# Three attention stages and two top-two expert mixtures over eight images

A Trainium2 kernel in raw Bass, and a series of changes to it. Each change is traced through the code, then its result is given.

The kernel runs a first attention stage over pairs of images, a second attention stage, an expert mixture, a third attention stage (`block4`) and a second expert mixture, each with its own instruction stream per engine. In `block4` the tensor engine projects values for eight images into PSUM banks 4 to 7 and then works through 32 groups of two heads: `scores`, `transposed` and `values`, with `out_transposed` and `final` once per image. The scalar engine copies scores out in `rounded`, takes exponentials and copies the transposed probabilities from bank `TB` to `pT3`; the vector engine centres, normalises, gathers and adds into `t`. `s3`, `p3` and `pT3` have two slots chosen by `g % 2`. Counting semaphores in `m3` order the engines' work on the groups, and `images` runs the first and last image unrolled around a `Fori` loop.

## The inputs

The reference program's inputs, by name, type and shape:

~~~text
x: float32 [8, 128, 16, 16]
L0_conv_Wq: float32 [16, 128]
L0_conv_bq: float32 [16]
L0_conv_Wk: float32 [16, 128]
L0_conv_bk: float32 [16]
L0_conv_Wv: float32 [128, 128]
L0_conv_bv: float32 [128]
L0_conv_gamma: float32 [1]
L0_conv_Wf: float32 [128, 128]
L0_conv_bn_w: float32 [128]
L0_conv_bn_b: float32 [128]
L0_conv_bn_mean: float32 [128]
L0_conv_bn_var: float32 [128]
L1_conv_Wq: float32 [64, 128]
L1_conv_bq: float32 [64]
L1_conv_Wk: float32 [64, 128]
L1_conv_bk: float32 [64]
L1_conv_Wv: float32 [128, 128]
L1_conv_bv: float32 [128]
L1_conv_Ws: float32 [16, 128]
L1_conv_bs: float32 [16]
L1_conv_We: float32 [16, 128]
L1_conv_be: float32 [16]
L2_attn_Wq: float32 [128, 128]
L2_attn_bq: float32 [128]
L2_attn_Wk: float32 [128, 128]
L2_attn_bk: float32 [128]
L2_attn_Wv: float32 [128, 128]
L2_attn_bv: float32 [128]
L2_attn_Wo: float32 [128, 128]
L2_attn_bo: float32 [128]
L2_ffn_gate_w: float32 [128, 8]
L2_ffn_gate_b: float32 [8]
L2_ffn_w1: float32 [8, 128, 512]
L2_ffn_b1: float32 [8, 512]
L2_ffn_w2: float32 [8, 512, 128]
L2_ffn_b2: float32 [8, 128]
L3_attn_Wq: float32 [128, 128]
L3_attn_Wkv: float32 [128, 256]
L3_attn_Wo: float32 [128, 128]
L3_attn_bo: float32 [128]
L3_ffn_router_w: float32 [128, 8]
L3_ffn_w1: float32 [8, 128, 256]
L3_ffn_w2: float32 [8, 256, 128]
L3_ffn_w3: float32 [8, 128, 256]
~~~

## The kernel

This version passes the check below. Parts that the changes do not touch are left out, as marked.

~~~python
from contextlib import ExitStack
import numpy as np
import concourse.bass as bass
from concourse import mybir
F32 = mybir.dt.float32
F32R = mybir.dt.float32r
BF16 = mybir.dt.bfloat16
ALU = mybir.AluOpType
ACT = mybir.ActivationFunctionType
AX = mybir.AxisListType
P = 128
B = 8
N = 256
S = N // P
T = B * N
H, DH = 8, 16
KD = 16
QK1 = 64
E = 8
TOPK = 2
F2 = 512
F3 = 256
CH = 512
NCH = T // CH
BLK = B * P
FREE_W = 2
FREE_ACC = 2
FREE_H = 3
FREE_Y = NCH + 1
BN_EPS = 1e-5
LN_EPS = 1e-5
PACK = [
# ... lines 33 to 41 left out
AT = {}
# ... lines 43 to 46 left out
NPACK = _at
class Chain:
# ... lines 49 to 54 left out
    def wait(self):
        if self.base is None:
            self.engine.wait_ge(self.sem, self.total + self.n)
        else:
            self.engine.wait_ge(self.sem, self.base + self.n)
    def loop(self, i, per):
        self.total += self.n
        self.base, self.n, self.per = i * per + self.total, 0, per
    def end(self, times):
        assert self.n == self.per, (self.n, self.per)
        self.total += times * self.per
        self.base, self.n = None, 0
def build(nc, a, out):
    ctx = ExitStack()
    with ctx:
        def sb(name, shape, dt=F32):
            return ctx.enter_context(nc.sbuf_tensor(name, shape, dt))
        def sem(name):
            return ctx.enter_context(nc.semaphore(name))
        ps = ctx.enter_context(nc.psum_tensor("ps", [P, 8, CH], F32))
        def psb(bank):
            return ps[:, bank, :].bitcast(BF16)
        w = sb("w", [P, NPACK])
        def wc(name, lo=0, hi=None, rows=P):
            x, y = AT[name]
            return w[0:rows, x + lo:(y if hi is None else x + hi)]
        ident = wc("ident")
        identb = sb("identb", [P, P], BF16)
        t = sb("t", [P, S, B, P])
        halfs = sb("halfs", [P, B])
        mu = sb("mu", [P, B])
        var = sb("var", [P, B])
        rstd = sb("rstd", [P, B])
        xc = sb("xc", [P, B, P])
        sq = sb("sq", [P, B, P])
        lnT = sb("lnT", [P, BLK])
        xH = sb("xH", [P, T], F32R)
        xL = sb("xL", [P, T], F32R)
        acc = sb("acc", [P, T])
        gd = nc.dram_tensor("gates_scratch", [2, E, T], F32, kind="Internal").ap()
        wb2 = sb("wb2", [P, B, 3 * P])
        bb2 = sb("bb2", [P, B, 3 * P])
        rtmp = sb("rtmp", [P, B, P])
        room = ExitStack()
        def own(name, shape, dt=F32):
            return room.enter_context(nc.sbuf_tensor(name, shape, dt))
# ... lines 101 to 123 left out
        aT1 = own("aT1", [KD, 2, P])
        names = ("xs qkp qk0 vtp vt0 ep nm ex an atp at0a at0v fp x1 prp pr kep ke z ez vd e1p nm1 ex1 a1 "
                 "a1p aT1 tp tdone").split()
        m = {n: sem("l01_" + n) for n in names}
        block = room.enter_context(nc.Block())
        chv, chp = Chain(None, dve_s), Chain(None, pool_s)
        @block.sync
        def _(sp):
            sp.dma_start(w[:], a["pack"]).then_inc(s_w, 16)
            with sp.Fori(0, 4) as j:
                sp.wait_ge(m["fp"], j + 1)
                sp.dma_start(xs[:].rearrange("c (b n) -> c b n", b=2),
                             a["x"][bass.ds(2 * j, 2)].rearrange("b c n -> c b n")).then_inc(m["xs"], 16)
        @block.gpsimd
        def _(pool):
            chp.engine = pool
            chp.done(pool.memset(halfs[:], -0.5))
            pool.wait_ge(s_w, 16)
            chp.done(pool.tensor_scalar(bn_s[:], wc("bn_var"), BN_EPS, None, ALU.add))
            chp.wait()
            chp.done(pool.tensor_tensor(bn_inv[:], bn_s[:], halfs[:, 0:1], ALU.pow))
            chp.wait()
            pool.tensor_tensor(bn_s[:], wc("bn_w"), bn_inv[:], ALU.mult).then_inc(s_set_p, 1)
            for dst, plain, turned in ((wb2, "Wqkv2", "Wqk2r"), (bb2, "bqkv2", "bqk2r")):
                for i, (c_, s_) in enumerate((("cosq", "sinq"), ("cosk", "sink"))):
                    def heads(name):
                        return wc(name, i * P, (i + 1) * P).rearrange("p (h d) -> p h d", h=H)[:, None].to_broadcast([P, B, H, DH])
                    def angle(name):
                        return wc(name).rearrange("p (b d) -> p b d", b=B)[:, :, None].to_broadcast([P, B, H, DH])
                    o = dst[:, :, i * P:(i + 1) * P].rearrange("p b (h d) -> p b h d", h=H)
                    r = rtmp[:].rearrange("p b (h d) -> p b h d", h=H)
                    chp.done(pool.tensor_tensor(o, heads(plain), angle(c_), ALU.mult))
                    chp.done(pool.tensor_tensor(r, heads(turned), angle(s_), ALU.mult))
                    chp.wait()
                    chp.done(pool.tensor_tensor(o, o, r, ALU.add))
                    chp.wait()
                chp.done(pool.tensor_copy(dst[:, :, 2 * P:], wc(plain, 2 * P, 3 * P)[:, None].to_broadcast([P, B, P])))
            chp.wait()
            pool.memset(acc[:], 0.0).then_inc(s_rot, 1)
        @block.tensor
        def _(pe):
# ... lines 165 to 167 left out
            pe.wait_ge(s_set_v, 2)
            pe.sem_inc(m["fp"], 1)
            with pe.Fori(0, 4) as j:
                pe.wait_ge(m["xs"], 16 * j + 16)
# ... lines 172 to 192 left out
                for b in range(2):
# ... lines 194 to 196 left out
                    f = pe.matmul(o, vT0[:, 2 * b + 1, :], AT0[:, 2 * b + 1, :], start=False, stop=True)
                f.then_inc(m["fp"], 1)
                pe.wait_ge(m["x1"], j + 1)
                for i in range(4):
# ... lines 201 to 215 left out
                for i in range(4):
                    o = ps[:, 0, i * P:(i + 1) * P]
                    pe.matmul(o, x1[:, i * P:(i + 1) * P], ident, start=True, stop=False)
                    f = pe.matmul(o, ke1[:, i * P:(i + 1) * P], aT1[:, i // 2, :], start=False, stop=True)
                f.then_inc(m["tp"], 1)
                pe.wait_ge(m["tdone"], j + 1)
        @block.scalar
        def _(act):
            act.wait_ge(s_set_v, 3)
            act.preload_act_table(ACT.Exp)
            with act.Fori(0, 4) as j:
                act.wait_ge(m["vtp"], j + 1)
                act.activation(vT0[:], ps[:, 2, :].rearrange("p (a b) -> p a b", a=4), ACT.Copy).then_inc(m["vt0"], 1)
                act.wait_ge(m["nm"], j + 1)
                for i in range(4):
                    act.activation(A0[:, i, :], ps[:, 3 + i // 2, (i % 2) * N:(i % 2 + 1) * N], ACT.Exp,
                                   bias=nm0[:, i:i + 1], accum_out=sm0[:, i:i + 1]).then_inc(m["ex"], 1)
                act.wait_ge(m["atp"], 2 * j + 1)
                act.activation(AT0[:, 0:2, :], ps[:, 5, :].rearrange("p (a b) -> p a b", a=2), ACT.Copy).then_inc(m["at0a"], 1)
                act.wait_ge(m["fp"], j + 2)
                act.activation(x1[:], ps[:, 0, :], ACT.Relu, bias=bn_t[:], scale=bn_s[:]).then_inc(m["x1"], 1)
                act.wait_ge(m["kep"], j + 1)
                act.activation(ke1[:], ps[0:KD, 5, :], ACT.Identity, bias=wc("be1", rows=KD)).then_inc(m["ke"], 1)
                act.wait_ge(m["z"], j + 1)
                act.activation(g1[:], g1[:], ACT.Exp, scale=-1.0 / QK1).then_inc(m["ez"], 1)
                act.wait_ge(m["nm1"], j + 1)
                for b in range(2):
                    act.activation(a1[:, b, :], ps[:, 6, b * KD:(b + 1) * KD], ACT.Exp, bias=nm1[:, b:b + 1],
                                   accum_out=sm1[:, b:b + 1]).then_inc(m["ex1"], 1)
        @block.vector
        def _(dve):
            chv.engine = dve
            dve.wait_ge(s_w, 16)
            dve.tensor_copy(identb[:], ident).then_inc(s_id, 1)
            dve.wait_ge(s_set_pe, 1)
            dve.tensor_scalar(gM[:], ps[:, 0, 0:P], wc("gamma"), None, ALU.mult).then_inc(s_set_v, 1)
# ... lines 252 to 255 left out
            with dve.Fori(0, 4) as j:
# ... lines 257 to 289 left out
                dve.tensor_copy(aT1[:], ps[0:KD, 7, 0:2 * P].rearrange("p (b c) -> p b c", b=2)).then_inc(m["aT1"], 1)
                dve.wait_ge(m["tp"], j + 1)
                dve.tensor_copy(t[:, :, bass.ds(2 * j, 2), :].rearrange("p s b c -> p b s c"),
                                ps[:, 0, :].rearrange("p (b s c) -> p b s c", b=2, s=2)).then_inc(m["tdone"], 1)
# ... lines 294 to 318 left out
        def ln_pool(pool, n):
            pool.wait_ge(ln["var"], n + 1)
            pool.tensor_tensor(rstd[:], var[:], halfs[:], ALU.pow).then_inc(ln["rst"], 1)
        m2 = {n: sem("at2_" + n) for n in "ltp lt qp qkv ep e on otp ot op done tbo".split()}
        block2 = room.enter_context(nc.Block())
        @block2.gpsimd
        def _(pool):
            chp.engine = pool
            pool.wait_ge(s_rot, 1)
            for s in range(S):
                ln_pool(pool, s)
                pool.wait_ge(ln["nrm"], s + 1)
                ts = t[:, s]
                pool.tensor_tensor(ts, ts, wc("bo2")[:, None].to_broadcast([P, B, P]), ALU.add).then_inc(m2["tbo"], 1)
        @block2.scalar
        def _(act):
            act.preload_act_table(ACT.Exp)
            for s in range(S):
                ln_scalar(act, s)
                act.wait_ge(m2["ltp"], s + 1)
                act.activation(lnT[:], ps[:, 0:2, :].rearrange("p a b -> p (a b)"), ACT.Copy).then_inc(m2["lt"], 1)
                act.wait_ge(m2["ep"], s + 1)
                act.activation(sc2[:], sc2[:], ACT.Exp).then_inc(m2["e"], 1)
                act.wait_ge(m2["otp"], s + 1)
                act.activation(oT2[:], ps[:, 0:2, :].rearrange("p a b -> p (a b)"), ACT.Copy).then_inc(m2["ot"], 1)
        @block2.tensor
        def _(pe):
            for s in range(S):
                pe.wait_ge(ln["nrm"], s + 1)
                for b in range(B):
                    e = pe.transpose(ps[:, b // 4, (b % 4) * P:(b % 4 + 1) * P], xc[:, b, :], ident)
                e.then_inc(m2["ltp"], 1)
                pe.wait_ge(m2["lt"], s + 1)
                pe.wait_ge(s_rot, 1)
                for g in range(2):
                    pe.wait_ge(m2["qkv"], 2 * s + g)
                    for b in range(4):
                        i = 4 * g + b
                        e = pe.matmul(ps[:, 4 + b, 0:3 * P], lnT[:, i * P:(i + 1) * P], wb2[:, i, :], start=True, stop=True)
                    e.then_inc(m2["qp"], 1)
                pe.wait_ge(m2["on"], s + 1)
                for b in range(B):
                    e = pe.transpose(ps[:, b // 4, (b % 4) * P:(b % 4 + 1) * P], o2[:, b, :], ident)
                e.then_inc(m2["otp"], 1)
                pe.wait_ge(m2["ot"], s + 1)
                for b in range(B):
                    e = pe.matmul(ps[:, 2 + b // 4, (b % 4) * P:(b % 4 + 1) * P], oT2[:, b * P:(b + 1) * P], wc("Wo2"),
                                  start=True, stop=True)
                e.then_inc(m2["op"], 1)
                pe.wait_ge(m2["done"], s + 1)
        @block2.vector
        def _(dve):
            chv.engine = dve
            for s in range(S):
                ln_vector(dve, chv, s, s)
                for g in range(2):
                    dve.wait_ge(m2["qp"], 2 * s + g + 1)
                    dve.tensor_tensor(qkv[:, 4 * g:4 * g + 4, :], ps[:, 4:8, 0:3 * P], bb2[:, 4 * g:4 * g + 4, :],
                                      ALU.add).then_inc(m2["qkv"], 1)
                dve.wait_ge(m2["qkv"], 2 * s + 2)
                for b in range(B):
                    chv.done(dve.tensor_tensor(prod[:], qkv[:, :, P:2 * P], qkv[:, b, 0:P][:, None].to_broadcast([P, B, P]), ALU.mult))
                    chv.wait()
                    chv.done(dve.tensor_reduce(sc2[:, b], prod[:].rearrange("p c (h d) -> p c h d", h=H), AX.X, ALU.add))
                    chv.wait()
                chv.done(dve.tensor_reduce(mx2[:], sc2[:].rearrange("p b c h -> p b h c"), AX.X, ALU.max))
                chv.wait()
                dve.tensor_tensor(sc2[:], sc2[:], mx2[:, :, None].to_broadcast([P, B, B, H]), ALU.subtract).then_inc(m2["ep"], 1)
                dve.wait_ge(m2["e"], s + 1)
                chv.done(dve.tensor_reduce(mx2[:], sc2[:].rearrange("p b c h -> p b h c"), AX.X, ALU.add))
                chv.wait()
                chv.done(dve.reciprocal(mx2[:], mx2[:]))
                for b in range(B):
                    chv.done(dve.tensor_tensor(prod[:].rearrange("p c (h d) -> p c h d", h=H),
                                               qkv[:, :, 2 * P:3 * P].rearrange("p c (h d) -> p c h d", h=H),
                                               sc2[:, b][:, :, :, None].to_broadcast([P, B, H, DH]), ALU.mult))
                    chv.wait()
                    chv.done(dve.tensor_reduce(o2[:, b], prod[:].rearrange("p c e -> p e c"), AX.X, ALU.add))
                    chv.wait()
                dve.tensor_tensor(o2[:].rearrange("p b (h d) -> p b h d", h=H), o2[:].rearrange("p b (h d) -> p b h d", h=H),
                                  mx2[:][:, :, :, None].to_broadcast([P, B, H, DH]), ALU.mult).then_inc(m2["on"], 1)
                dve.wait_ge(m2["op"], s + 1)
                dve.wait_ge(m2["tbo"], s + 1)
                ts = t[:, s]
                dve.tensor_tensor(ts, ts, ps[:, 2:4, :].rearrange("p a (b c) -> p (a b) c", c=P), ALU.add).then_inc(m2["done"], 1)
# ... lines 404 to 406 left out
        def experts(layer, w_in, n_up, hid, gate_w, gate_b):
            hc = hid // P
            wcols = (n_up + 1) * hid
            n_bias = hc + 1 if layer == 0 else 0
            room.close()
            lg = own(f"lg_{layer}", [P, B, E])
# ... lines 413 to 421 left out
            G = own(f"G_{layer}", [P, 2, T])
# ... lines 423 to 433 left out
            zw = [[sem(f"ex{layer}_w{p}"), sem(f"ex{layer}_g{p}")] for p in range(2)]
            fin = {n: sem(f"fin{layer}_" + n) for n in "tp done st".split()}
            gi = layer * S
            blk = room.enter_context(nc.Block())
            lnn = {0: 2, 1: 6}[layer]
            @blk.sync
            def _(sp):
                for s in range(S):
                    sp.wait_ge(gs["gT"], s + 1 + gi)
                    sp.dma_start(gd[layer].rearrange("e (b s n) -> e b s n", b=B, s=S)[:, :, s, :],
                                 gT[:].rearrange("e (b n) -> e b n", b=B)).then_inc(gs["st"], 16)
                    sp.wait_ge(gs["st"], 16 * (s + 1 + gi))
                with sp.Fori(0, E // 2) as j:
                    for p in range(2):
                        e = 2 * j + p
                        sp.wait_ge(z["split"], e + 1)
                        sp.dma_start(wraw[:, p, :], w_in[bass.ds(e, 1)].rearrange("e p n -> p (e n)")).then_inc(zw[p][0], 16)
                        sp.wait_ge(z["yg"], NCH * e + 1)
                        sp.dma_start(G[:, p, :], gd[layer][bass.ds(e, 1), :].to_broadcast([P, T])).then_inc(zw[p][1], 16)
                if layer == 1:
                    for c in range(NCH):
                        sp.wait_ge(fin["done"], c + 1)
                        sp.dma_start(out.rearrange("b c n -> c b n")[:, 2 * c:2 * c + 2, :],
                                     acc[:, c * CH:(c + 1) * CH].rearrange("c (b n) -> c b n", b=2)).then_inc(fin["st"], 16)
                    sp.wait_ge(fin["st"], 16 * NCH)
            @blk.gpsimd
            def _(pool):
                chp.engine = pool
                for s in range(S):
                    ln_pool(pool, s + lnn)
                if layer == 1:
                    chp.done(pool.memset(acc[:], 0.0))
                    chp.wait()
                pool.sem_inc(z["split"], FREE_W)
                pool.sem_inc(z["acc"], FREE_ACC)
                def lower(j, p):
                    pool.wait_ge(z["wH"], 2 * j + p + 1)
                    pool.tensor_tensor(wL[:, p, 0:wcols], wraw[:, p, 0:wcols], wH[:, p, 0:wcols].bitcast(F32), ALU.subtract).then_inc(z["split"], 1)
                lower(0, 0)
                for j, k, last in rounds(pool):
                    if k == 1:
                        lower(j, 1)
                    if k == NCH + 1 and not last:
                        lower(j + 1, 0)
                    c = k % NCH
                    pool.wait_ge(z["yg"], 2 * NCH * j + k + 1 + FREE_Y)
                    pool.tensor_tensor(acc[:, c * CH:(c + 1) * CH], acc[:, c * CH:(c + 1) * CH], yg[:, k % 2, :], ALU.add).then_inc(z["acc"], 1)
            @blk.scalar
            def _(act):
                act.preload_act_table(ACT.Exp)
                for s in range(S):
                    ln_scalar(act, s + lnn)
                    act.wait_ge(gs["ltp"], s + 1 + gi)
                    act.activation(lnT[:], ps[:, 0:2, :].rearrange("p a b -> p (a b)"), ACT.Copy).then_inc(gs["lt"], 1)
                    act.wait_ge(gs["ep"], s + 1 + gi)
                    act.activation(pg[:], lg[:], ACT.Exp).then_inc(gs["e"], 1)
                act.preload_act_table(ACT.Gelu if layer == 0 else ACT.Silu)
                for j, k, last in rounds(act):
                    item = 2 * NCH * j + k
                    act.wait_ge(z["hl"], 2 * (item - 1) + FREE_H)
                    for h in range(hc):
                        act.wait_ge(z["hp"], item * hc + h + 1)
                        if layer == 0:
                            act.activation(hraw[:, k % 2, h, :], ps[:, h, :], ACT.Gelu,
                                           bias=bias[:, k // NCH, h:h + 1]).then_inc(z["act"], 1)
                        else:
                            act.activation(hraw[:, k % 2, h, :], ps[:, 2 * h, :], ACT.Silu).then_inc(z["act"], 1)
            @blk.tensor
            def _(pe):
# ... lines 503 to 518 left out
                def up(j, k):
# ... lines 520 to 523 left out
                    for h in range(hc):
                        if not (isinstance(item, int) and item == 0):
                            pe.wait_ge(z["act"] if layer == 0 else z["hm"], (item - 1) * hc + h + 1)
                        for u in range(n_up):
                            at = u * hid + h * P
# ... lines 529 to 544 left out
                up(0, 0)
                for j, k, last in rounds(pe):
                    if not (last and k == 2 * NCH - 1):
                        up(j, k + 1)
                    down(j, k)
                if layer == 0:
                    pe.wait_ge(z["acc"], E * NCH + FREE_ACC)
                    for s in range(S):
                        for b in range(B):
                            x = pe.transpose(ps[:, 2 * s + b // 4, (b % 4) * P:(b % 4 + 1) * P],
                                             acc[:, (b * S + s) * P:(b * S + s + 1) * P], ident)
                        x.then_inc(fin["tp"], 1)
                else:
                    pe.wait_ge(z["yg"], E * NCH + FREE_Y)
                    for c in range(NCH):
                        for i in range(4):
                            x = pe.transpose(ps[:, c, i * P:(i + 1) * P], t[:, i % 2, 2 * c + i // 2, :], ident)
                        x.then_inc(fin["tp"], 1)
            @blk.vector
            def _(dve):
                chv.engine = dve
                for s in range(S):
# ... lines 567 to 573 left out
                    if gate_b is None:
                        chv.done(dve.tensor_copy(lg[:], ps[:, 2, 0:B * E].rearrange("p (b e) -> p b e", b=B)))
                    else:
                        chv.done(dve.tensor_tensor(lg[:], ps[:, 2, 0:B * E].rearrange("p (b e) -> p b e", b=B),
                                                   wc(gate_b)[:, None].to_broadcast([P, B, E]), ALU.add))
# ... lines 579 to 601 left out
                    if layer == 0:
                        k.then_inc(gs["g"], 1)
                    else:
                        chv.done(k)
                        chv.wait()
# ... lines 607 to 623 left out
                def gated(j, k):
# ... lines 625 to 630 left out
                    if layer == 0:
                        dve.scalar_tensor_tensor(yg[:, k % 2, :], ps[:, 4 + k % 2, :], bias[:, p, hc:hc + 1],
                                                 gsl, ALU.add, ALU.mult).then_inc(z["yg"], 1)
                    else:
                        dve.tensor_tensor(yg[:, k % 2, :], ps[:, 4 + k % 2, :], gsl, ALU.mult).then_inc(z["yg"], 1)
                upper(0, 0)
                for j, k, last in rounds(dve):
                    item = 2 * NCH * j + k
                    if layer == 1:
# ... lines 640 to 642 left out
                    for g in range(2):
                        dve.wait_ge(z["act"] if layer == 0 else z["hm"], item * hc + (g + 1) * half)
                        if g == 0:
                            dve.wait_ge(z["yp"], item - 1 + FREE_Y)
# ... lines 647 to 652 left out
                    if k == 1:
                        upper(j, 1)
                    if k == NCH + 1 and not last:
                        upper(j + 1, 0)
                    if k == 2 * NCH - 1:
                        gated(j, k)
                if layer == 0:
                    for s in range(S):
                        dve.wait_ge(fin["tp"], s + 1)
                        dve.tensor_tensor(t[:, s], t[:, s], ps[:, 2 * s:2 * s + 2, :].rearrange("p a (b c) -> p (a b) c", c=P), ALU.add).then_inc(fin["done"], 1)
                    dve.wait_ge(fin["done"], S)
                else:
                    dve.wait_ge(z["acc"], E * NCH + FREE_ACC)
                    for c in range(NCH):
                        dve.wait_ge(fin["tp"], c + 1)
                        dve.tensor_tensor(acc[:, c * CH:(c + 1) * CH], acc[:, c * CH:(c + 1) * CH], ps[:, c, :], ALU.add).then_inc(fin["done"], 1)
        experts(0, a["ex2"], 1, F2, "gate2", "gateb2")
        room.close()
        wq3H, wq3L = own("wq3H", [P, 2 * P], F32R), own("wq3L", [P, 2 * P], F32R)
        wk3H, wk3L = own("wk3H", [P, 2 * P], F32R), own("wk3L", [P, 2 * P], F32R)
        wv3H, wv3L = own("wv3H", [P, P], F32R), own("wv3L", [P, P], F32R)
        wo3 = own("wo3", [P, 3, P], BF16)
        wtmp = own("wtmp", [P, P])
        q3H, q3L = own("q3H", [P, 2, N], F32R), own("q3L", [P, 2, N], F32R)
        k3H, k3S = own("k3H", [P, 2, N], F32R), own("k3S", [P, 2, N], F32R)
        v3r = own("v3r", [P, 2, S, P])
        vp3 = own("vp3", [P, B, S, H, 3, DH], BF16)
        mx3 = own("mx3", [P, H // 2, 2 * S])
        sm3 = own("sm3", [P, H // 2, 2 * S])
        smb3 = own("smb3", [P, H // 2, 2 * S], BF16)
        s3 = own("s3", [P, 2, 2 * S, N], BF16)
        p3 = own("p3", [P, 2, 2 * S, N], BF16)
        pT3 = own("pT3", [P, 2, 2, S, N], BF16)
        o3b = own("o3b", [P, S, P], BF16)
        oT3 = own("oT3", [P, N], BF16)
        m3 = {n: sem("at3_" + n) for n in
              "wl wo ltp lt xl vp vb vr v2 v qkp kh ks sp sb sub ex p tp pt op o otp ot fp done tbo".split()}
        block4 = room.enter_context(nc.Block())
        QKB, TB, SB, OB = 0, 1, 2, 6
        def images(engine, step):
            for g in range(4):
                step(0, g, True, False)
            with engine.Fori(1, B - 1) as b:
                for g in range(4):
                    step(b, g, False, False)
            for g in range(4):
                step(B - 1, g, False, True)
        def ahead(b, g, n):
            return (b, g + n) if g + n < 4 else (b + 1, g + n - 4)
        def by_head(x):
            return x.rearrange("p s (h d) -> p s h d", h=H)
        @block4.gpsimd
        def _(pool):
            for s in range(S):
                ln_pool(pool, s + 4)
                pool.wait_ge(ln["nrm"], s + 5)
                ts = t[:, s]
                pool.tensor_tensor(ts, ts, wc("bo3")[:, None].to_broadcast([P, B, P]), ALU.add).then_inc(m3["tbo"], 1)
            for b in range(B):
                pool.wait_ge(m3["v2"], b + 1)
                pool.tensor_tensor(vp3[:, b, :, :, 2, :], by_head(v3r[:, b % 2]), vp3[:, b, :, :, 1, :], ALU.subtract).then_inc(m3["v"], 1)
        @block4.scalar
        def _(act):
            act.preload_act_table(ACT.Exp)
            for s in range(S):
                ln_scalar(act, s + 4)
                act.wait_ge(m3["ltp"], s + 1)
                act.activation(lnT[:], ps[:, 0:2, :].rearrange("p a b -> p (a b)"), ACT.Copy).then_inc(m3["lt"], 1)
            def qk(n, g):
                act.wait_ge(m3["qkp"], n + 1)
                act.activation(q3H[:, g, :], ps[:, QKB, 0:N], ACT.Copy, scale=DH ** -0.5)
                act.activation(k3H[:, g, :], ps[:, QKB, N:2 * N], ACT.Copy).then_inc(m3["kh"], 1)
            def rounded(b, g):
                i = 4 * b + g
                act.wait_ge(m3["sp"], i + 1)
                if not (isinstance(b, int) and i < 2):
                    act.wait_ge(m3["ex"], 4 * (i - 1))
                act.activation(s3[:, g % 2], ps[:, SB + 2 * (g % 2):SB + 2 * (g % 2) + 2, :].rearrange("p a (s n) -> p (a s) n", s=2), ACT.Copy).then_inc(m3["sb"], 1)
            def exponentials(b, g):
                i = 4 * b + g
                act.wait_ge(m3["sub"], 4 * i + 4)
                if not (isinstance(b, int) and i < 2):
                    act.wait_ge(m3["tp"], i - 1)
                for r in range(4):
                    act.activation(p3[:, g % 2, r, :], s3[:, g % 2, r, :], ACT.Exp, accum_out=sm3[:, g, r:r + 1]).then_inc(m3["ex"], 1)
            def evacuate(b, g):
                i = 4 * b + g
                act.wait_ge(m3["tp"], i + 1)
                if not (isinstance(b, int) and i < 2):
                    act.wait_ge(m3["op"], i - 1)
                act.activation(pT3[:, g % 2].rearrange("p h k n -> p (h k n)"), psb(TB), ACT.Copy).then_inc(m3["pt"], 1)
            qk(0, 0)
            qk(1, 1)
            for b in range(B):
                act.wait_ge(m3["vp"], b + 1)
                act.activation(vp3[:, b, :, :, 0, :], by_head(ps[:, 4 + b % 4, 0:N].rearrange("p (s c) -> p s c", s=S)),
                               ACT.Copy).then_inc(m3["vb"], 1)
            rounded(0, 0)
            rounded(0, 1)
            exponentials(0, 0)
            def step(b, g, first, last):
                if not (last and g >= 2):
                    rounded(*ahead(b, g, 2))
                if not (first and g == 0):
                    evacuate(*((b, g - 1) if g else (b - 1, 3)))
                if not (last and g == 3):
                    exponentials(*ahead(b, g, 1))
                if g % 2 == 0 and not last:
                    qk(2 * b + 2 + g // 2, g // 2)
            images(act, step)
            evacuate(B - 1, 3)
        @block4.tensor
        def _(pe):
            for s in range(S):
                pe.wait_ge(ln["nrm"], s + 5)
                for b in range(B):
                    x = pe.transpose(ps[:, b // 4, (b % 4) * P:(b % 4 + 1) * P], xc[:, b, :], ident)
                x.then_inc(m3["ltp"], 1)
                pe.wait_ge(m3["lt"], s + 1)
            pe.wait_ge(m3["wl"], 3)
            pe.wait_ge(m3["wo"], 1)
            pe.wait_ge(m3["xl"], S)
            def qk(b, g):
                n = 2 * b + g
                if not (isinstance(b, int) and n == 0):
                    pe.wait_ge(m3["ks"], n)
                xa, xb = xH[:, bass.ds(b * N, N)], xL[:, bass.ds(b * N, N)]
                for i, (wh, wl) in enumerate(((wq3H, wq3L), (wk3H, wk3L))):
                    o, c = ps[:, QKB, i * N:(i + 1) * N], slice(g * P, (g + 1) * P)
                    pe.matmul(o, wh[:, c], xa, start=True, stop=False)
                    pe.matmul(o, wh[:, c], xb, start=False, stop=False)
                    x = pe.matmul(o, wl[:, c], xa, start=False, stop=True)
                x.then_inc(m3["qkp"], 1)
            def scores(b, g):
                i = 4 * b + g
                if g % 2 == 0:
                    pe.wait_ge(m3["ks"], 2 * b + g // 2 + 1)
                if not (isinstance(b, int) and i < 2):
                    pe.wait_ge(m3["sb"], i - 1)
                for h in (2 * g, 2 * g + 1):
                    r, q = 32 * (h % 4), h // 4
                    for s in range(S):
                        o = ps[:, SB + 2 * (g % 2) + h % 2, s * N:(s + 1) * N]
                        pe.matmul(o, q3H[r:r + 32, q, s * P:(s + 1) * P], k3S[r:r + 32, q, :], start=True, stop=False)
                        x = pe.matmul(o, q3L[r:r + 32, q, s * P:(s + 1) * P], k3S[r:r + 32, q, :], start=False, stop=True)
                x.then_inc(m3["sp"], 1)
            def transposed(b, g):
                i = 4 * b + g
                pe.wait_ge(m3["p"], 4 * i + 4)
                if not (isinstance(b, int) and i == 0):
                    pe.wait_ge(m3["pt"], i)
                if g in (1, 2) and not (isinstance(b, int) and b == 0):
                    pe.wait_ge(m3["ot" if g == 1 else "done"], b)
                for h in range(2):
                    for kt in range(S):
                        for s in range(S):
                            x = pe.transpose(psb(TB)[:, ((h * S + kt) * S + s) * P:((h * S + kt) * S + s + 1) * P],
                                             p3[:, g % 2, h * S + s, kt * P:(kt + 1) * P], identb[:])
                x.then_inc(m3["tp"], 1)
            def values(b, g):
                i = 4 * b + g
                pe.wait_ge(m3["pt"], i + 1)
                if g == 0 and not (isinstance(b, int) and b == 0):
                    pe.wait_ge(m3["o"], b)
                for h in (2 * g, 2 * g + 1):
                    for s in range(S):
                        for kt in range(S):
                            v = vp3[:, bass.ds(b, 1), kt, h].rearrange("p b a d -> p (b a d)")
                            x = pe.matmul(ps[:, OB + s, h * 48:(h + 1) * 48], pT3[:, g % 2, h % 2, kt, s * P:(s + 1) * P], v,
                                          start=kt == 0, stop=kt == 1)
                x.then_inc(m3["op"], 1)
            def out_transposed(b):
                pe.wait_ge(m3["o"], b + 1)
                for s in range(S):
                    x = pe.transpose(psb(TB)[:, s * P:(s + 1) * P], o3b[:, s, :], identb[:])
                x.then_inc(m3["otp"], 1)
            def final(b):
                pe.wait_ge(m3["ot"], b + 1)
                for s in range(S):
                    for i in range(3):
                        x = pe.matmul(ps[:, TB, s * P:(s + 1) * P], oT3[:, s * P:(s + 1) * P], wo3[:, i, :], start=i == 0, stop=i == 2)
                x.then_inc(m3["fp"], 1)
            qk(0, 0)
            for b in range(B):
                if b >= 4:
                    pe.wait_ge(m3["vr"], b - 3)
                for s in range(S):
                    o, c = ps[:, 4 + b % 4, s * P:(s + 1) * P], slice(b * N + s * P, b * N + (s + 1) * P)
                    pe.matmul(o, xH[:, c], wv3H[:], start=True, stop=False)
                    pe.matmul(o, xL[:, c], wv3H[:], start=False, stop=False)
                    x = pe.matmul(o, xH[:, c], wv3L[:], start=False, stop=True)
                x.then_inc(m3["vp"], 1)
                if b == 0:
                    qk(0, 1)
            scores(0, 0)
            pe.wait_ge(m3["v"], B)
            scores(0, 1)
            scores(0, 2)
            def step(b, g, first, last):
                if not (last and g >= 1):
                    scores(*ahead(b, g, 3))
                if g % 2 == 0 and not last:
                    qk(b + 1, g // 2)
                if not (first and g == 0):
                    values(*((b, g - 1) if g else (b - 1, 3)))
                if g == 1 and not first:
                    out_transposed(b - 1)
                if g == 2 and not first:
                    final(b - 1)
                transposed(b, g)
            images(pe, step)
            values(B - 1, 3)
            out_transposed(B - 1)
            final(B - 1)
        @block4.vector
        def _(dve):
            chv.engine = dve
            for name, wh, wl in (("Wq3", wq3H, wq3L), ("Wk3", wk3H, wk3L), ("Wv3", wv3H, wv3L)):
                chv.done(dve.tensor_copy(wh[:], wc(name)))
                chv.wait()
                dve.tensor_tensor(wl[:], wc(name), wh[:].bitcast(F32), ALU.subtract).then_inc(m3["wl"], 1)
            chv.done(dve.tensor_copy(wo3[:, 0], wc("Wo3")))
            chv.wait()
            chv.done(dve.tensor_tensor(wtmp[:], wc("Wo3"), wo3[:, 0], ALU.subtract))
            chv.wait()
            chv.done(dve.tensor_copy(wo3[:, 1], wtmp[:]))
            chv.wait()
            dve.tensor_tensor(wo3[:, 2], wtmp[:], wo3[:, 1], ALU.subtract).then_inc(m3["wo"], 1)
            for s in range(S):
                ln_vector(dve, chv, s, s + 4)
# ... lines 883 to 886 left out
                dve.tensor_tensor(gate_feature_major(xL, s), lnv, gate_feature_major(xH, s).bitcast(F32), ALU.subtract).then_inc(m3["xl"], 1)
            def qk(n, g):
                dve.wait_ge(m3["kh"], n + 1)
                dve.scalar_tensor_tensor(q3L[:, g, :], ps[:, QKB, 0:N], DH ** -0.5, q3H[:, g, :].bitcast(F32), ALU.mult, ALU.subtract)
                dve.scalar_tensor_tensor(k3S[:, g, :], k3H[:, g, :].bitcast(F32), wc("kmask"), ps[:, QKB, N:2 * N],
                                         ALU.mult, ALU.add).then_inc(m3["ks"], 1)
            def centre(b, g):
                dve.wait_ge(m3["sb"], 4 * b + g + 1)
                chv.done(dve.tensor_reduce(mx3[:, g, :], s3[:, g % 2], AX.X, ALU.max))
                chv.wait()
                for r in range(4):
                    dve.tensor_scalar(s3[:, g % 2, r, :], s3[:, g % 2, r, :], mx3[:, g, r:r + 1], None, ALU.subtract).then_inc(m3["sub"], 1)
            def normalise(b, g):
                dve.wait_ge(m3["ex"], 4 * (4 * b + g) + 4)
                chv.done(dve.tensor_copy(smb3[:, g, :], sm3[:, g, :]))
                chv.wait()
                chv.done(dve.reciprocal(sm3[:, g, :], smb3[:, g, :]))
                chv.wait()
                for r in range(4):
                    dve.tensor_scalar(p3[:, g % 2, r, :], p3[:, g % 2, r, :], sm3[:, g, r:r + 1], None, ALU.mult).then_inc(m3["p"], 1)
            def gather(b):
                dve.wait_ge(m3["op"], 4 * b + 4)
                if not isinstance(b, int) or b > 0:
                    dve.wait_ge(m3["otp"], b)
                with nc.allow_low_precision(reason="the reference's output here is bfloat16; the sum itself is float32"):
                    dve.tensor_reduce(by_head(o3b[:]), ps[:, OB:OB + 2, 0:384].rearrange("p s (h a d) -> p s h d a", h=H, a=3),
                                      AX.X, ALU.add).then_inc(m3["o"], 1)
            def copy_out(b):
                dve.wait_ge(m3["otp"], b + 1)
                if not isinstance(b, int) or b > 0:
                    dve.wait_ge(m3["fp"], b)
                dve.tensor_copy(oT3[:], psb(TB)[:, 0:N]).then_inc(m3["ot"], 1)
            def add(b):
                dve.wait_ge(m3["fp"], b + 1)
                tb = t[:, :, bass.ds(b, 1), :].rearrange("p s b c -> p s (b c)")
                dve.tensor_tensor(tb, tb, ps[:, TB, 0:N].rearrange("p (s c) -> p s c", s=S), ALU.add).then_inc(m3["done"], 1)
            def split_values(b):
                dve.wait_ge(m3["vb"], b + 1)
                if b >= 2:
                    dve.wait_ge(m3["v"], b - 1)
                dve.tensor_tensor(by_head(v3r[:, b % 2]), by_head(ps[:, 4 + b % 4, 0:N].rearrange("p (s c) -> p s c", s=S)),
                                  vp3[:, b, :, :, 0, :], ALU.subtract).then_inc(m3["vr"], 1)
                dve.wait_ge(m3["vr"], b + 1)
                dve.tensor_copy(vp3[:, b, :, :, 1, :], by_head(v3r[:, b % 2])).then_inc(m3["v2"], 1)
            qk(0, 0)
            qk(1, 1)
            for b in range(B):
                split_values(b)
            centre(0, 0)
            def step(b, g, first, last):
                if not (last and g == 3):
                    centre(*ahead(b, g, 1))
                normalise(b, g)
                if g == 2 and not first:
                    add(b - 1)
                if g % 2 == 0 and not last:
                    qk(2 * b + 2 + g // 2, g // 2)
                if g == 0 and not first:
                    gather(b - 1)
                if g == 1 and not first:
                    copy_out(b - 1)
            dve.wait_ge(m3["tbo"], S)
            for g in range(4):
                step(0, g, True, False)
            with dve.Fori(1, B - 1) as b:
                chv.loop(b - 1, 12)
                for g in range(4):
                    step(b, g, False, False)
            chv.end(B - 2)
            for g in range(4):
                step(B - 1, g, False, True)
            gather(B - 1)
            copy_out(B - 1)
            add(B - 1)
        experts(1, a["ex3"], 2, F3, "router3", None)
        room.close()
def _layout(inp):
    def rows(v):
        return np.tile(np.asarray(v).reshape(1, -1), (P, 1))
    def col(v):
        v = np.asarray(v).reshape(-1, 1)
        return np.concatenate([v, np.zeros((P - len(v), 1), np.float32)])
    def swap(x):
        y = x.reshape(*x.shape[:-1], -1, 2, DH // 2)[..., ::-1, :]
        return y.reshape(x.shape)
    def slots(x):
        return np.repeat(x.reshape(P, H, 1, DH), 2, axis=2).reshape(P, 2 * H * DH)
    f = (np.arange(B, dtype=np.float64)[:, None] / 10000.0 ** (np.arange(0, DH, 2) / DH)[None, :]).astype(np.float32)
    cos = np.cos(np.concatenate([f, f], 1))
    sin = np.sin(np.concatenate([-f, f], 1))
    wq, wk, wv = (inp[f"L2_attn_W{n}"].T for n in "qkv")
    bq, bk, bv = (inp[f"L2_attn_b{n}"] for n in "qkv")
    parts = {
# ... lines 980 to 1003 left out
def kernel(**inputs):
# ... lines 1005 to 1008 left out
    args = {k: nc.dram_tensor(f"in_{k}", v.shape, mybir.dt.from_np(v.dtype), kind="ExternalInput").ap() for k, v in arrays.items()}
    out = nc.dram_tensor("out", (B, P, N), F32, kind="ExternalOutput").ap()
# ... lines 1011 to 1014 left out
~~~

## The check

Each version is built for the chip and then run in the instruction-level simulator with its race detector on. The run must end, and the outputs must be finite and agree with the reference within bounds. A version can fail by a data race (a PSUM bank conflict among them), a semaphore race, a deadlock, NaN or inf, wrong values, a read of memory that it has not written, or a refusal by the build. The simulator fills memory that was never written with NaN and refuses most reads of bytes that still belong to an earlier tile.

## Change 1, to the kernel above

~~~diff
--- before.py
+++ after.py
@@ -753,8 +753,6 @@
             def step(b, g, first, last):
                 if not (last and g >= 2):
                     rounded(*ahead(b, g, 2))
-                if not (first and g == 0):
-                    evacuate(*((b, g - 1) if g else (b - 1, 3)))
                 if not (last and g == 3):
                     exponentials(*ahead(b, g, 1))
                 if g % 2 == 0 and not last:
@@ -845,8 +843,8 @@
                 if b == 0:
                     qk(0, 1)
             scores(0, 0)
+            scores(0, 1)
             pe.wait_ge(m3["v"], B)
-            scores(0, 1)
             scores(0, 2)
             def step(b, g, first, last):
                 if not (last and g >= 1):
@@ -904,6 +902,12 @@
                 chv.wait()
                 for r in range(4):
                     dve.tensor_scalar(p3[:, g % 2, r, :], p3[:, g % 2, r, :], sm3[:, g, r:r + 1], None, ALU.mult).then_inc(m3["p"], 1)
+            def evacuate(b, g):
+                i = 4 * b + g
+                dve.wait_ge(m3["tp"], i + 1)
+                if not (isinstance(b, int) and i < 2):
+                    dve.wait_ge(m3["op"], i - 1)
+                dve.tensor_copy(pT3[:, g % 2].rearrange("p h k n -> p (h k n)"), psb(TB)).then_inc(m3["pt"], 1)
             def gather(b):
                 dve.wait_ge(m3["op"], 4 * b + 4)
                 if not isinstance(b, int) or b > 0:
@@ -936,6 +940,8 @@
             def step(b, g, first, last):
                 if not (last and g == 3):
                     centre(*ahead(b, g, 1))
+                if not (first and g == 0):
+                    evacuate(*((b, g - 1) if g else (b - 1, 3)))
                 normalise(b, g)
                 if g == 2 and not first:
                     add(b - 1)
@@ -955,6 +961,7 @@
             chv.end(B - 2)
             for g in range(4):
                 step(B - 1, g, False, True)
+            evacuate(B - 1, 3)
             gather(B - 1)
             copy_out(B - 1)
             add(B - 1)
~~~

The change takes the per-step `evacuate` calls from the scalar engine to a new vector-engine `evacuate`, with its own closing call, and issues `scores(0, 1)` before the wait on `m3["v"]`. Two things are to be checked: whether the banks `scores(0, 1)` writes have no value-projection readers left by then, and whether `evacuate(B - 1, 3)` runs on exactly one engine.

The value projection of image `b` goes to bank `4 + b % 4`, so image 4 returns to bank 4. In that loop the tensor engine's last wait is `vr >= 4`, the split of image 3. The vector engine reads image 4 in `split_values(4)`, which raises `vr` to 5. `scores(0, 1)` has `g % 2 == 1` and writes `SB + 2`, bank 4, then bank 5. With `i == 1` it takes neither the `ks` nor the `sb` wait, and `ks >= 1` before `scores(0, 0)` comes from vector `qk(0, 0)`, ahead of every split. The `v` wait now stands behind it, so its first matmul can write bank 4 while `split_values(4)` reads it. The Trainium skill's "PSUM — Partial Sum Buffer" calls that a collision, which hardware does not arbitrate.

The scalar engine loses only its per-step call; `evacuate(B - 1, 3)` after `images(act, step)` stays, and the vector engine gains one. Both wait for `tp >= 32` and `op >= 30`, then read bank 1 and write `pT3[:, 1]` unordered. This second fault lies in the last image; the bank 4 race, in the prologue, is met first.

Verdict: it fails with a data race.

Result: the version failed with a data race.

~~~text
PsumBankConflict: PSUM bank conflict (core 0): PE WRITE(ps) and the earlier DVE READ(ps) both use PSUM bank 4, partitions 0-31, and nothing orders them: the earlier instruction is DVE instruction #423 and engine PE is only synchronized with DVE instructions through #421. Two engines may not access one 2048-byte PSUM bank within the same 32-partition quadrant at the same time, reads included and whether or not their bytes overlap (here partitions 0-127 on DVE and 0-127 on PE): the bank is one single-ported RAM per partition and the hardware does not arbitrate. On trn2 the NEFF runs to completion and NRT reports TRAINIUM_NC_ERROR_TYPE_PSUM_COLLISION (NRT_EXEC_COMPLETED_WITH_ERR, code 1004), a colliding read can return corrupted data and a colliding Activation or DVE write is mostly dropped; measured for every pairing of a PE write, an Activation read or write and a DVE read or write in one block, clean across quadrants and across banks. Order the two with a semaphore wait, or put them on different banks. (neuron-cc's scheduler fences such pairs, in a pass concourse does not run; Tile serializes the accesses to each PSUM bank.)
[cut]
~~~

## Change 2, to the kernel above

~~~diff
--- before.py
+++ after.py
@@ -735,12 +735,6 @@
                     act.wait_ge(m3["tp"], i - 1)
                 for r in range(4):
                     act.activation(p3[:, g % 2, r, :], s3[:, g % 2, r, :], ACT.Exp, accum_out=sm3[:, g, r:r + 1]).then_inc(m3["ex"], 1)
-            def evacuate(b, g):
-                i = 4 * b + g
-                act.wait_ge(m3["tp"], i + 1)
-                if not (isinstance(b, int) and i < 2):
-                    act.wait_ge(m3["op"], i - 1)
-                act.activation(pT3[:, g % 2].rearrange("p h k n -> p (h k n)"), psb(TB), ACT.Copy).then_inc(m3["pt"], 1)
             qk(0, 0)
             qk(1, 1)
             for b in range(B):
@@ -753,14 +747,11 @@
             def step(b, g, first, last):
                 if not (last and g >= 2):
                     rounded(*ahead(b, g, 2))
-                if not (first and g == 0):
-                    evacuate(*((b, g - 1) if g else (b - 1, 3)))
                 if not (last and g == 3):
                     exponentials(*ahead(b, g, 1))
                 if g % 2 == 0 and not last:
                     qk(2 * b + 2 + g // 2, g // 2)
             images(act, step)
-            evacuate(B - 1, 3)
         @block4.tensor
         def _(pe):
             for s in range(S):
@@ -904,6 +895,12 @@
                 chv.wait()
                 for r in range(4):
                     dve.tensor_scalar(p3[:, g % 2, r, :], p3[:, g % 2, r, :], sm3[:, g, r:r + 1], None, ALU.mult).then_inc(m3["p"], 1)
+            def evacuate(b, g):
+                i = 4 * b + g
+                dve.wait_ge(m3["tp"], i + 1)
+                if not (isinstance(b, int) and i < 2):
+                    dve.wait_ge(m3["op"], i - 1)
+                dve.tensor_copy(pT3[:, g % 2].rearrange("p h k n -> p (h k n)"), psb(TB)).then_inc(m3["pt"], 1)
             def gather(b):
                 dve.wait_ge(m3["op"], 4 * b + 4)
                 if not isinstance(b, int) or b > 0:
@@ -936,6 +933,8 @@
             def step(b, g, first, last):
                 if not (last and g == 3):
                     centre(*ahead(b, g, 1))
+                if not (first and g == 0):
+                    evacuate(*((b, g - 1) if g else (b - 1, 3)))
                 normalise(b, g)
                 if g == 2 and not first:
                     add(b - 1)
@@ -955,6 +954,7 @@
             chv.end(B - 2)
             for g in range(4):
                 step(B - 1, g, False, True)
+            evacuate(B - 1, 3)
             gather(B - 1)
             copy_out(B - 1)
             add(B - 1)
~~~

The change moves `evacuate`, its per-step calls and its closing call from the scalar engine to the vector engine, where each step but the first runs it between `centre` and `normalise`. Two things are to be checked: whether the waits linking `evacuate`, `normalise`, `copy_out` and `transposed` can all be met in program order, and whether `pt` rises exactly once for each group copied from `TB` into `pT3`.

Let `i = 4 * b + g`. In vector step `i`, `centre` needs `sb >= i + 2`, from scalar step `i - 1`. `evacuate` of group `i - 1` then needs `tp >= i` and `op >= i - 2`, from tensor steps `i - 1` and `i - 2`, and `normalise` needs `ex` from scalar step `i - 1`. So tensor step `i` receives `pt >= i` and `p >= 4 * i + 4`. `copy_out(b - 1)` in step `(b, 1)` needs `otp >= b`; `out_transposed(b - 1)` stands behind `values(b, 0)`, whose `pt >= 4 * b + 1` that vector step has already given. `transposed(b, 1)` waits for `ot >= b` only afterwards. No wait points back along its own chain.

The scalar function and both its calls are gone. Vector steps 1 to 31 raise `pt` 31 times and the closing call makes it 32, which `values(B - 1, 3)` needs. `transposed` waits for `pt >= i` before rewriting `TB`. For group `i`, `op >= i - 1` protects the `pT3` slot that `values` read two groups back. `evacuate` makes no `chv.done`, so `chv.loop(b - 1, 12)` still counts right.

Verdict: it passes the check.

Result: the version passed the check.

## Change 3, on top of change 2

~~~diff
--- before.py
+++ after.py
@@ -688,7 +688,7 @@
         m3 = {n: sem("at3_" + n) for n in
               "wl wo ltp lt xl vp vb vr v2 v qkp kh ks sp sb sub ex p tp pt op o otp ot fp done tbo".split()}
         block4 = room.enter_context(nc.Block())
-        QKB, TB, SB, OB = 0, 1, 2, 6
+        QKB, TB, SB, OTB, FB, OB = 0, 1, 2, 4, 5, 6
         def images(engine, step):
             for g in range(4):
                 step(0, g, True, False)
@@ -727,7 +727,7 @@
                 act.wait_ge(m3["sp"], i + 1)
                 if not (isinstance(b, int) and i < 2):
                     act.wait_ge(m3["ex"], 4 * (i - 1))
-                act.activation(s3[:, g % 2], ps[:, SB + 2 * (g % 2):SB + 2 * (g % 2) + 2, :].rearrange("p a (s n) -> p (a s) n", s=2), ACT.Copy).then_inc(m3["sb"], 1)
+                act.activation(s3[:, g % 2], ps[:, SB:SB + 2, :].rearrange("p a (s n) -> p (a s) n", s=2), ACT.Copy).then_inc(m3["sb"], 1)
             def exponentials(b, g):
                 i = 4 * b + g
                 act.wait_ge(m3["sub"], 4 * i + 4)
@@ -735,6 +735,11 @@
                     act.wait_ge(m3["tp"], i - 1)
                 for r in range(4):
                     act.activation(p3[:, g % 2, r, :], s3[:, g % 2, r, :], ACT.Exp, accum_out=sm3[:, g, r:r + 1]).then_inc(m3["ex"], 1)
+            def copy_out(b):
+                act.wait_ge(m3["otp"], b + 1)
+                if not isinstance(b, int) or b > 0:
+                    act.wait_ge(m3["fp"], b)
+                act.activation(oT3[:], psb(OTB)[:, 0:N], ACT.Copy).then_inc(m3["ot"], 1)
             qk(0, 0)
             qk(1, 1)
             for b in range(B):
@@ -749,9 +754,12 @@
                     rounded(*ahead(b, g, 2))
                 if not (last and g == 3):
                     exponentials(*ahead(b, g, 1))
-                if g % 2 == 0 and not last:
+                if g % 2 == 1 and not last:
                     qk(2 * b + 2 + g // 2, g // 2)
+                if g == 1 and not first:
+                    copy_out(b - 1)
             images(act, step)
+            copy_out(B - 1)
         @block4.tensor
         def _(pe):
             for s in range(S):
@@ -778,12 +786,12 @@
                 i = 4 * b + g
                 if g % 2 == 0:
                     pe.wait_ge(m3["ks"], 2 * b + g // 2 + 1)
-                if not (isinstance(b, int) and i < 2):
-                    pe.wait_ge(m3["sb"], i - 1)
+                if not (isinstance(b, int) and i == 0):
+                    pe.wait_ge(m3["sb"], i)
                 for h in (2 * g, 2 * g + 1):
                     r, q = 32 * (h % 4), h // 4
                     for s in range(S):
-                        o = ps[:, SB + 2 * (g % 2) + h % 2, s * N:(s + 1) * N]
+                        o = ps[:, SB + h % 2, s * N:(s + 1) * N]
                         pe.matmul(o, q3H[r:r + 32, q, s * P:(s + 1) * P], k3S[r:r + 32, q, :], start=True, stop=False)
                         x = pe.matmul(o, q3L[r:r + 32, q, s * P:(s + 1) * P], k3S[r:r + 32, q, :], start=False, stop=True)
                 x.then_inc(m3["sp"], 1)
@@ -792,8 +800,6 @@
                 pe.wait_ge(m3["p"], 4 * i + 4)
                 if not (isinstance(b, int) and i == 0):
                     pe.wait_ge(m3["pt"], i)
-                if g in (1, 2) and not (isinstance(b, int) and b == 0):
-                    pe.wait_ge(m3["ot" if g == 1 else "done"], b)
                 for h in range(2):
                     for kt in range(S):
                         for s in range(S):
@@ -814,14 +820,18 @@
                 x.then_inc(m3["op"], 1)
             def out_transposed(b):
                 pe.wait_ge(m3["o"], b + 1)
+                if not isinstance(b, int) or b > 0:
+                    pe.wait_ge(m3["ot"], b)
                 for s in range(S):
-                    x = pe.transpose(psb(TB)[:, s * P:(s + 1) * P], o3b[:, s, :], identb[:])
+                    x = pe.transpose(psb(OTB)[:, s * P:(s + 1) * P], o3b[:, s, :], identb[:])
                 x.then_inc(m3["otp"], 1)
             def final(b):
                 pe.wait_ge(m3["ot"], b + 1)
+                if not isinstance(b, int) or b > 0:
+                    pe.wait_ge(m3["done"], b)
                 for s in range(S):
                     for i in range(3):
-                        x = pe.matmul(ps[:, TB, s * P:(s + 1) * P], oT3[:, s * P:(s + 1) * P], wo3[:, i, :], start=i == 0, stop=i == 2)
+                        x = pe.matmul(ps[:, FB, s * P:(s + 1) * P], oT3[:, s * P:(s + 1) * P], wo3[:, i, :], start=i == 0, stop=i == 2)
                 x.then_inc(m3["fp"], 1)
             qk(0, 0)
             for b in range(B):
@@ -908,15 +918,10 @@
                 with nc.allow_low_precision(reason="the reference's output here is bfloat16; the sum itself is float32"):
                     dve.tensor_reduce(by_head(o3b[:]), ps[:, OB:OB + 2, 0:384].rearrange("p s (h a d) -> p s h d a", h=H, a=3),
                                       AX.X, ALU.add).then_inc(m3["o"], 1)
-            def copy_out(b):
-                dve.wait_ge(m3["otp"], b + 1)
-                if not isinstance(b, int) or b > 0:
-                    dve.wait_ge(m3["fp"], b)
-                dve.tensor_copy(oT3[:], psb(TB)[:, 0:N]).then_inc(m3["ot"], 1)
             def add(b):
                 dve.wait_ge(m3["fp"], b + 1)
                 tb = t[:, :, bass.ds(b, 1), :].rearrange("p s b c -> p s (b c)")
-                dve.tensor_tensor(tb, tb, ps[:, TB, 0:N].rearrange("p (s c) -> p s c", s=S), ALU.add).then_inc(m3["done"], 1)
+                dve.tensor_tensor(tb, tb, ps[:, FB, 0:N].rearrange("p (s c) -> p s c", s=S), ALU.add).then_inc(m3["done"], 1)
             def split_values(b):
                 dve.wait_ge(m3["vb"], b + 1)
                 if b >= 2:
@@ -936,14 +941,12 @@
                 if not (first and g == 0):
                     evacuate(*((b, g - 1) if g else (b - 1, 3)))
                 normalise(b, g)
-                if g == 2 and not first:
-                    add(b - 1)
-                if g % 2 == 0 and not last:
+                if g % 2 == 1 and not last:
                     qk(2 * b + 2 + g // 2, g // 2)
                 if g == 0 and not first:
                     gather(b - 1)
-                if g == 1 and not first:
-                    copy_out(b - 1)
+                if g == 2 and not first:
+                    add(b - 1)
             dve.wait_ge(m3["tbo"], S)
             for g in range(4):
                 step(0, g, True, False)
@@ -956,7 +959,6 @@
                 step(B - 1, g, False, True)
             evacuate(B - 1, 3)
             gather(B - 1)
-            copy_out(B - 1)
             add(B - 1)
         experts(1, a["ex3"], 2, F3, "router3", None)
         room.close()
~~~

The change keeps scores in one pair of banks, gives `out_transposed` and `final` their own banks `OTB` and `FB`, moves `copy_out` to the scalar engine and shifts the scalar and vector `qk` to odd groups. Two things are to be checked: whether every write to `SB`, `OTB` and `FB` waits for the bank's last reader, and whether the `sb`, `ks`, `kh`, `otp` and `ot` waits form no cycle.

`scores` writes `SB + h % 2`, banks 2 and 3, for every group. Group `i > 0` waits for `sb >= i`, so `rounded` of group `i - 1`, the pair's only reader in `block4`, has finished. `out_transposed(b)` writes bank 4 behind `ot >= b`, after `copy_out(b - 1)`; `final(b)` writes bank 5 behind `done >= b`, after `add(b - 1)`. Value projections held both banks earlier, and `pe.wait_ge(m3["v"], B)` in the prologue follows all eight splits.

In tensor step `i`, `scores` of group `i + 3` needs `sb >= i + 3`. `rounded` of group `i + 2` opens scalar step `i` and needs scores issued in tensor step `i - 1`. In step `(b, 1)`, `ks >= 2 * b + 3` comes from vector `qk`, behind `kh` from scalar `qk`, behind `qkp` from tensor step `(b, 0)`. In step `(b, 3)` the same chain starts from tensor step `(b, 2)`. Scalar `copy_out(b - 1)` follows the `qk` of step `(b, 1)`, so its wait for `otp >= b` does not hold the first chain back, and tensor step `(b, 1)` meets it before the second chain starts. `out_transposed(b - 1)` comes later in tensor step `(b, 1)`, and `final(b - 1)` waits for `ot >= b` only in `(b, 2)`. No chain closes.

Verdict: it passes the check.

Result: the version passed the check.

## Change 4, on top of change 3

~~~diff
--- before.py
+++ after.py
@@ -846,21 +846,20 @@
                 if b == 0:
                     qk(0, 1)
             scores(0, 0)
+            scores(0, 1)
             pe.wait_ge(m3["v"], B)
-            scores(0, 1)
-            scores(0, 2)
             def step(b, g, first, last):
-                if not (last and g >= 1):
-                    scores(*ahead(b, g, 3))
-                if g % 2 == 0 and not last:
-                    qk(b + 1, g // 2)
+                if not (last and g >= 2):
+                    scores(*ahead(b, g, 2))
                 if not (first and g == 0):
                     values(*((b, g - 1) if g else (b - 1, 3)))
                 if g == 1 and not first:
                     out_transposed(b - 1)
+                transposed(b, g)
+                if g % 2 == 0 and not last:
+                    qk(b + 1, g // 2)
                 if g == 2 and not first:
                     final(b - 1)
-                transposed(b, g)
             images(pe, step)
             values(B - 1, 3)
             out_transposed(B - 1)
~~~

The change has the tensor engine run `scores` two groups ahead instead of three, places `transposed` before `qk` and `final`, and issues `scores(0, 1)` before the wait on `m3["v"]`. Two things are to be checked: whether `scores(0, 1)` writes only banks free of value projections still to be read, and whether the scalar and vector engines' waits on `sp`, `qkp`, `tp` and `fp` can all be met.

`scores(0, 1)` writes `SB + h % 2`, banks 2 and 3; value projections lie in `4 + b % 4`, banks 4 to 7. The only earlier content that `block4` puts in its banks is group 0's scores, and it waits for `sb >= 1`, raised by `rounded(0, 0)`. The scalar engine reaches that after eight `vp` counts, all issued ahead of `scores(0, 0)`. `values`, `out_transposed` and `final`, which write banks 4 to 7, still come after the `v` wait.

Scalar step `i` needs `sp >= i + 3`, raised by the first action of tensor step `i`. That action needs `sb >= i + 2` from scalar step `i - 1` and, at even `g`, `ks` from vector step `i - 1`. Scalar `qk` at odd `g` needs `qkp` from the tensor step before. `exponentials` and `evacuate` need `tp >= i`, from tensor step `i - 1`. `add(b - 1)` in vector step `(b, 2)` needs `fp >= b`, and `final(b - 1)` now stands behind `transposed(b, 2)`. Its `p >= 16 * b + 12` and `pt >= 4 * b + 2` come from `normalise` and `evacuate`, ahead of `add` in that vector step. Every wait is met.

Verdict: it passes the check.

Result: the version passed the check.
